# A change to a kernel

A Trainium2 kernel in raw Bass for eight cores. Each change is traced through the code before it is run; then its result is given, and at the end why.

## The inputs

The reference program's inputs, by name, type and shape, before any split over the cores:

~~~text
L0_attn_x: float32 [16, 2048, 1024]
L0_attn_ln1_w: float32 [1024]
L0_attn_ln1_b: float32 [1024]
L0_attn_in_proj_w: float32 [4256, 1024]
L0_attn_conv_w: float32 [2176, 4]
L0_attn_conv_b: float32 [2176]
L0_attn_dt_bias: float32 [32]
L0_attn_A_log: float32 [32]
L0_attn_D: float32 [32]
L0_attn_norm_w: float32 [2048]
L0_attn_out_proj_w: float32 [1024, 2048]
L0_attn_ln2_w: float32 [1024]
L0_attn_ln2_b: float32 [1024]
L0_attn_mlp_w1: float32 [4096, 1024]
L0_attn_mlp_b1: float32 [4096]
L0_attn_mlp_w2: float32 [1024, 4096]
L0_attn_mlp_b2: float32 [1024]
L0_ffn_W1: float32 [1024, 4096]
L0_ffn_b1: float32 [4096]
L0_ffn_quantum_phases: float32 [4096]
L0_ffn_quantum_weights_real: float32 [4096]
L0_ffn_quantum_weights_imag: float32 [4096]
L0_ffn_W2: float32 [4096, 1024]
L0_ffn_b2: float32 [1024]
~~~

## The kernel

This version passes the check below. Parts that the changes do not touch are left out, as marked.

~~~python
import math
import numpy as np
import concourse.bass as bass
import concourse.mybir as mybir
from concourse.bass_utils import run_bass_kernel_spmd
F32 = mybir.dt.float32
F16 = mybir.dt.float16
AF = mybir.ActivationFunctionType
ALU = mybir.AluOpType
D = 1024
DI = 2048
NPAIR = 16
DFF = 4096
LSEQ = 2048
T = 4096
TT = 512
NT = T // TT
EPS = 1e-5
NCORE = 8
NCH = 34
XW = 516
NSLOT = 5
KC = 32
KD = 40
MASKED = -30000.0
FLOOR = -85.0
OFF = {
    "bc": (27, 65, 66), "cx0": 63, "cxd": 33, "cxt": (18, 24, 35), "cxo": 49, "nip": 7,
    "cm": (-6, 14, 29, 43, 59), "sp": 25, "sc": 53, "de": 60, "we": 68, "tu": 87, "so": 114, "base": 4,
    "na": 7, "sa": 32, "sb": 26, "s0": 56, "out": 11, "gat": 17, "upd": 17, "gts": 20, "inn": -1, "dec": -3,
    "ln2": (37, 15, 13, 37, 76, 21), "lnm": (190, 6, 12, 426, 441, 15), "tot": (6, 0, 8),
    "rms": (270, 8, 22, 14, 20, 6), "bt": 125, "aff": 3, "p0": (18, 26, 34, 45),
}
PI_HI = 3.140625
PI_LO = math.pi - 3.140625
RND = 12582912.0
PCOL = {}
_c = 0
for _n, _w in [("ln1w", 8), ("ln1b", 8), ("ln2w", 8), ("ln2b", 8), ("b1", 32), ("b2", 8),
               ("th", 32), ("wr", 32), ("wi", 32), ("mb1", 32), ("mb2", 8), ("nw", 16),
               ("cw", 72), ("cb", 18), ("Dp", 16), ("dtb", 1), ("al", 1), ("lo", 1), ("nlo", 1)]:
    PCOL[_n] = (_c, _w)
    _c += _w
NPRM = _c
class Sem:
    def __init__(self, handle, name):
        self.h = handle
        self.name = name
        self.n = 0
class Prog:
    def __init__(self, nc):
        self.nc = nc
        self.q = {e: [] for e in ("pe", "act", "dve", "pool", "sp")}
        self.own = {e: self.sem("s_" + e) for e in ("pe", "act", "dve", "pool")}
        self.met = {}
    def sem(self, name):
        return Sem(self.nc.alloc_semaphore(name), name)
    def emit(self, e, fn, after=(), sem=None, amt=1, mark=True):
        need = {}
        for tok in after:
            if tok is None:
                continue
            s, v = tok
            if v > self.met.get((e, s.name), 0):
                need[s.name] = (s, v) if s.name not in need or need[s.name][1] < v else need[s.name]
        for s, v in need.values():
            self.met[(e, s.name)] = v
        tok = None
        if sem is None and mark:
            sem = self.own[e]
        if sem is not None:
# ... lines 72 to 74 left out
        return tok
    def dma(self, e, out, in_, after, sem):
        return self.emit(e, lambda g: g.dma_start(out=out, in_=in_), after, sem, 16)
    def finalize(self, blk):
        def runner(name):
            def body(eng):
                for waits, fn, sem, amt in self.q[name]:
                    for s, v in waits:
                        eng.wait_ge(s.h, v)
                    if fn is not None:
                        ins = fn(eng)
                        if sem is not None:
                            ins.then_inc(sem.h, amt)
            return body
# ... lines 89 to 91 left out
        blk.gpsimd(runner("pool"))
        blk.sync(runner("sp"))
class Ring:
    def __init__(self, items):
        self.items = items
        self.i = 0
        self.hold = [() for _ in items]
    def take(self):
        for _ in self.items:
            k = self.i
            self.i = (self.i + 1) % len(self.items)
            if self.hold[k] is not None:
                after = self.hold[k]
                self.hold[k] = None
                return k, self.items[k], after
        raise AssertionError("ring empty")
    def put(self, k, *toks):
        assert self.hold[k] is None
        self.hold[k] = toks
def build_program():
    nc = bass.Bass("TRN2", target_bir_lowering=False)
    dram = lambda n, sh, dt, k="Internal": nc.dram_tensor(n, sh, dt, kind=k).ap()
# ... lines 114 to 129 left out
    xd2 = dram("xd2", [128, 8 * T], F16)
    scr = dram("scr", [64, 512], F16)
    B = Prog(nc)
    sb = lambda n, sh, dt: nc.alloc_sbuf_tensor(n, sh, dt)
    actb = sb("actb", [128, 32 * TT], F16)
    zx = sb("zx", [128, 16 * TT + 18 * XW], F16)
    X = [sb(f"X{i}", [128, 8 * TT], F16) for i in range(4)]
    H = [sb(f"H{i}", [128, 8 * TT], F16) for i in range(2)]
    wslot = [sb(f"w{i}", [128, 2048], F16) for i in range(NSLOT)]
    L = sb("L", [128, 4096], F16)
    R = [sb(f"R{i}", [128, 512], F16) for i in range(2)]
    RE = [sb(f"RE{i}", [128, 512], F16) for i in range(2)]
    carry = sb("carry", [128, 2048], F16)
    hcb = [sb(f"hc{i}", [128, 512], F16) for i in range(2)]
    exd = [sb(f"exd{i}", [128, 512], F32) for i in range(3)]
    Gb = [sb(f"G{i}", [128, 1024], F16) for i in range(2)]
    Eb = [sb(f"E{i}", [128, 512], F16) for i in range(2)]
    Sm = sb("Sm", [128, 512], F32)
    BT2 = sb("BT2", [128, 4 * 192], F16)
    tok_dt = sb("tokdt", [128, 256], F32)
    dxb = [sb(f"dx{i}", [128, 4 * 192], F16) for i in range(2)]
    dxwb = [sb(f"dxw{i}", [128, 512], F16) for i in range(2)]
    ytb = [sb("yt0", [128, 512], F16)]
    mean = sb("mean", [128, 512], F32)
    rs = sb("rs", [128, 512], F32)
    r12 = sb("r12", [128, 512], F32)
    sqb = [sb(f"sq{i}", [128, 512], F16) for i in range(6)]
    xsb = [sb(f"xs{i}", [128, 512], F16) for i in range(2)]
    cvb = [sb(f"cv{i}", [128, 512], F32) for i in range(6)]
    rms = sb("rms", [128, 512], F32)
    xrb = [sb(f"xr{i}", [128, 512], F16) for i in range(2)]
    ones16 = sb("ones16", [128, 128], F16)
    iden16 = sb("iden16", [128, 128], F16)
    iden32 = sb("iden32", [64, 64], F32)
    tri = sb("tri", [128, 128], F16)
    prm = sb("prm", [128, NPRM], F32)
    prx = sb("prx", [128, 32 * 2 + 16], F32)
    sbar = sb("sbar", [128, 18 * 4], F16)
    dAb = sb("dA", [128, 64], F32)
    pbank = [nc.alloc_psum_tensor(f"pb{i}", [128, 512], F32) for i in range(8)]
    pf = [p[:, :] for p in pbank]
    ph = [p[:, :].bitcast(F16) for p in pbank]
    dense = Ring([0, 1, 2, 3])
    dering = Ring([4, 5, 6])
    tuy = Ring([7])
    P = lambda n, c=0: prm[:, PCOL[n][0] + c:PCOL[n][0] + c + 1]
    PW = lambda n: prm[:, PCOL[n][0]:PCOL[n][0] + PCOL[n][1]]
    px = lambda i, w=32: prx[:, 32 * i:32 * i + w]
    sbias, Kc = px(0), px(1)
    pxa, pxb, pxc, pxd = (rms[:, 32 * i:32 * i + 32] for i in range(4))
    hb2 = prx[:, 64:72]
    epsc = prx[:, 72:73]
    eps2c = prx[:, 73:74]
    onec = prx[:, 74:75]
    Aneg = prx[:, 75:76]
    zeroc = prx[:, 76:77]
    zc = lambda i: zx[:, i * TT:(i + 1) * TT]
    XS0 = 16 * TT
    xrow = lambda c, a, b: zx[:, XS0 + c * XW + a:XS0 + c * XW + b]
    xdat = lambda c: xrow(c, 4, XW)
    xs_all = zx[:, XS0:XS0 + 18 * XW].rearrange("p (c t) -> p c t", c=18)
    ch = lambda t, c: t[:, c * TT:(c + 1) * TT]
    def mm(out, lhsT, rhs, start, stop, after=(), mark=False, tp=None):
        return B.emit("pe", lambda e: e.matmul(out, lhsT, rhs, start=start, stop=stop, tile_position=tp),
                      after, mark=mark)
    def tr(out, in_, iden, after=(), mark=False):
        return B.emit("pe", lambda e: e.transpose(out, in_, iden), after, mark=mark)
    def act(out, in_, func, after=(), bias=0.0, scale=1.0):
        if func == AF.Copy or (func in (AF.Square, AF.Exp, AF.Silu) and isinstance(bias, float)):
            return B.emit("act", lambda e: e.activation(out, in_, func, scale=scale), after)
        return B.emit("act", lambda e: e.activation(out, in_, func, bias=bias, scale=scale), after)
    def ts(out, in_, s1, s2, o0, o1=None, after=()):
        if o1 is None:
            return B.emit("dve", lambda e: e.tensor_scalar(out, in_, s1, None, o0), after)
        return B.emit("dve", lambda e: e.tensor_scalar(out, in_, s1, s2, o0, o1), after)
    def tt(out, a, b, op, after=()):
        return B.emit("dve", lambda e: e.tensor_tensor(out, a, b, op), after)
    def stt(out, a, s, b, o0, o1, after=()):
        return B.emit("dve", lambda e: e.scalar_tensor_tensor(out, a, s, b, o0, o1), after)
    def cp(out, in_, after=(), eng="dve"):
        return B.emit(eng, lambda e: e.tensor_copy(out, in_), after)
    def fill(out, v, after=(), eng="dve"):
        return B.emit(eng, lambda e: e.memset(out, v), after)
    agenda = {}
    state = {"pos": 0}
    def at(pos, fn, *args):
        assert pos > state["pos"], (pos, state["pos"])
        agenda.setdefault(pos, []).append((fn, args))
    def tick():
        state["pos"] += 1
        for fn, args in agenda.pop(state["pos"], ()):
            fn(*args)
    g_c = B.sem("g_c")
    g_i = B.sem("g_i")
    y_c = B.sem("y_c")
    y_c2 = B.sem("y_c2")
    t_prm = B.dma("sp", prm[:, :], c_prm, (), y_c)
    t_cst = B.dma("sp", iden32[:, :], c_iden[0:64, 0:64], (), y_c2)
    B.dma("pool", iden16[:, :], c_iden, (), g_c)
    B.dma("pool", tri[:, :], c_tri, (), g_c)
    t_id16 = B.dma("pool", Eb[0][64:128, 0:256], c_blk, (), g_c)
    xsem = [B.sem(f"x_ld{i}") for i in range(4)]
    xfree = [()] * 4
    tok = {}
    def load_x(key, t, src, slot):
        assert xfree[slot] is not None
        tok[key] = B.dma("pool", X[slot][:, :], src, xfree[slot], xsem[slot])
        xfree[slot] = None
    ttile = lambda d, t: d[:, t * 8 * TT:(t + 1) * 8 * TT]
    stage = [actb[:, i * 8192:(i + 1) * 8192].bitcast(F32) for i in range(2)]
    xst = [B.sem(f"x_st{i}") for i in range(16)]
    t_xst = {}
    for tl in range(2):
        for c in range(8):
            t_xst[(tl, c)] = B.dma("sp", ch(stage[tl], c), ch(ttile(xin, tl), c), (), xst[tl * 8 + c])
    v_ones = fill(ones16[:, :], 1.0)
    t_still = fill(BT2[:, :], 0.0)
    fill(epsc, EPS)
    fill(eps2c, EPS * EPS)
    fill(onec, 1.0)
    fill(zeroc, 0.0)
    t_zero = fill(carry[:, :], 0.0)
    fill(sbar[:, :], 0.0)
    t_low = fill(xrow(16, 0, XW)[0:64, :], 0.0)
    for buf in dxb:
        fill(buf[:, :], 0.0)
    t = ts(pxa, PW("th"), 1.0 / math.pi, RND, ALU.mult, ALU.add, (t_prm,))
    t = ts(pxa, pxa, -RND, None, ALU.add, after=(t,))
    t = stt(pxb, pxa, -PI_HI, PW("th"), ALU.mult, ALU.add, (t,))
    t = stt(pxb, pxa, -PI_LO, pxb, ALU.mult, ALU.add, (t,))
    t_r = t
    a1 = act(pxc, pxb, AF.Sin, (t_r,), scale=0.5)
    a2 = act(pxd, pxb, AF.Sin, scale=1.0)
    a3 = act(Aneg, P("al"), AF.Exp, (t_prm, t))
    t = stt(sbias, PW("b1"), 0.1, pxb, ALU.mult, ALU.add, (t,))
    t = tt(pxa, pxc, pxc, ALU.mult, (a1,))
    t = ts(pxa, pxa, -2.0, 1.0, ALU.mult, ALU.add, (t,))
    t = tt(pxa, pxa, PW("wr"), ALU.mult, (t,))
    t2 = tt(pxc, pxd, PW("wi"), ALU.mult, (a2,))
    t = tt(pxa, pxa, pxc, ALU.add, (t2,))
    t = stt(Kc, pxa, 0.1, PW("wi"), ALU.mult, ALU.mult, (t,))
    ts(Aneg, Aneg, -1.0, None, ALU.mult, after=(a3,))
    t_prep = ts(hb2, PW("b2"), 0.5, None, ALU.mult)
    NUNIT = {"f1": 16, "f2": 16, "ip": 17, "op": 8, "m1": 16, "m2": 16}
    phases = [("F", 1, (0, 1)), ("F", 1, (2, 3)), ("F", 1, (4, 5)), ("IP", 0),
              ("F", 1, (6,)), ("F", 1, (7,))]
    for p in range(NT):
        phases.append(("OP", p))
        phases.append(("IP", p + 1) if p + 1 < NT else ("F", 2, (0,)))
        phases.append(("M", p))
    phases += [("F", 2, (1, 2)), ("F", 2, (3, 4)), ("F", 2, (5, 6)), ("F", 2, (7,))]
    units = []
    start = {}
    n = 0
    for phs in phases:
        start[phs] = n
        if phs[0] == "F":
            ks = ("f1", "f2")
            n += 512 * len(phs[2])
        elif phs[0] == "M":
            ks = ("m1", "m2")
# ... lines 291 to 305 left out
    def load_unit(after):
# ... lines 307 to 312 left out
        if i < NSLOT:
            after = (t_xst[(0, 7)] if i < 2 else t_xst[(1, 2 * i - 1)],)
        cols = min(2048, wsrc[k].shape[1] - u * 2048)
        sl = wslot[s][:, 0:cols]
        part = slice(u * 2048, u * 2048 + cols)
        if (k, u) in incache:
            loaded[i] = B.dma("sp", sl, cache[k][:, part], tuple(after) + tuple(incache[(k, u)]), wsem[s])
        else:
            loaded[i] = B.dma("pool", sl, wsrc[k][:, part], after, wcsem[s])
            incache[(k, u)] = (B.dma("sp", cache[k][:, part], sl, (loaded[i],), wbsem[s]),)
    def unit(k, u):
        i = wstate["use"]
        assert units[i] == (k, u), (units[i], k, u)
        wstate["use"] += 1
        return wslot[i % NSLOT], loaded[i], i
    def unit_done(i, t_pe):
        k, u = units[i]
        after = [t_pe]
        if i < 32:
            after += list(incache[(k, u)])
        load_unit(after)
# ... lines 334 to 337 left out
    def cast_job(k, a, b):
        s = csem[cast_i[0] % 2]
        cast_i[0] += 1
        t_c = B.dma("pool", cache[k][:, a:b], wsrc[k][:, a:b], ((s, s.n),) if s.n else (), s)
        for u in range(a // 2048, (b + 2047) // 2048):
            incache[(k, u)] = incache.get((k, u), ()) + (t_c,)
    jobs = []
    for k in ("ip", "m1", "m2"):
        tot = wsrc[k].shape[1]
        jobs += [(k, a, min(a + 4096, tot)) for a in range(0, tot, 4096)]
    for j, job in enumerate(jobs):
        at(1030 + 112 * j if j < 17 else 3370 + 125 * (j - 17), cast_job, *job)
    def decay_constants():
        t = t_id16
        for k in range(2):
            t = fill(RE[k][:, :], 0.0, (t,), "pool")
            t = fill(R[k][:, :], 0.0, (t,), "pool")
            B.dma("pool", R[k][KC:KD, :], c_neg, (t,), g_i)
            t = cp(R[k][64:128, :].rearrange("p (c t) -> p c t", c=4),
                   Eb[0][64:128, 128:256].unsqueeze(1).to_broadcast([64, 4, 128]), (t,), "pool")
        t = fill(L[:, :], 0.0, (t,), "pool")
        t_blk = cp(L[64:128, :].rearrange("p (h s) -> p h s", h=32),
                   Eb[0][64:128, 0:128].unsqueeze(1).to_broadcast([64, 32, 128]), (t,), "pool")
        tok["ind"] = B.dma("pool", L[0:KD, :], c_ind, (t_blk,), g_i)
    at(850, decay_constants)
    opst = Ring([0, 1])
# ... lines 364 to 366 left out
    def op_load(j):
        a = j * 512
        k, _, after = opst.take()
        t_l = B.dma("pool", exd[k][:, :], wsrc["op"][:, a:a + 512], after, opsem[k])
        opo[j] = (k, t_l)
    def op_scale(j):
        a = j * 512
        k, t_l = opo[j]
        kc0 = (a // 128) % 16
        nwb = prm[:, PCOL["nw"][0] + kc0:PCOL["nw"][0] + kc0 + 4].unsqueeze(2).to_broadcast([128, 4, 128])
        t_v = tt(Gb[k][:, 0:512].rearrange("p (k m) -> p k m", k=4),
                 exd[k][:, :].rearrange("p (k m) -> p k m", k=4), nwb, ALU.mult,
                 (t_l, (opwb[k], opwb[k].n) if opwb[k].n else None))
        opst.put(k, t_v)
        t_w = B.dma("pool", cache["op"][:, a:a + 512], Gb[k][:, 0:512], (t_v,), opwb[k])
        u = a // 2048
        incache[("op", u)] = incache.get(("op", u), ()) + (t_w,)
# ... lines 384 to 388 left out
    rqr = sqr
    cvr = Ring(cvb)
    tmpr = lntr = cvr
    xrr = Ring(xrb)
    hfree = [(), ()]
    def ln_stats(key, src, ready, pos, d, ring, lag, tot=4, groups=((0, 1, 2, 3), (4, 5, 6, 7)), later=False):
        st = {}
        def square(c, g):
            k, buf, af = sqr.take()
            st[c] = (k, buf, act(buf[:, :], ch(src, c), AF.Square, af + (tok[ready(c)],)))
            if c == g[0]:
                st["x", g] = (None, ch(src, c), tok[ready(c)])
            elif c == g[1]:
                k, buf, af = xsr.take()
                st["x", g] = (k, buf[:, :], tt(buf[:, :], ch(src, c - 1), ch(src, c), ALU.add,
                                            af + (tok[ready(c - 1)], tok[ready(c)])))
            else:
                k, buf, t_x = st["x", g]
                st["x", g] = (k, buf, tt(buf, buf, ch(src, c), ALU.add, (t_x, tok[ready(c)])))
        def fold(c, g):
            if c > g[0]:
                k, buf, t_s = st["sum", g]
                kn, bn, t_a = st[c]
                t_s = tt(buf[:, :], buf[:, :], bn[:, :], ALU.add, (t_s, t_a))
                sqr.put(kn, t_s)
                st["sum", g] = (k, buf, t_s)
            else:
                st["sum", g] = st[c]
            st["last", g] = c
        def total(g):
# ... lines 419 to 425 left out
            kx, bx, t_x = st["x", g]
            k, buf, t_s = st["sum", g]
            st["ts"] = mm(pf[bs], ones16[:, :], bx, first, last, (afs if first else ()) + (t_x, v_ones), mark=True)
            st["tq"] = mm(pf[bq], ones16[:, :], buf[:, :], first, last, (afq if first else ()) + (t_s,), mark=True)
            if kx is not None:
                xsr.put(kx, st["ts"])
            sqr.put(k, st["tq"])
        for g in groups:
            for c in g:
                at(pos + c * d, square, c, g)
                at(pos + c * d + lag, fold, c, g)
            at(pos + g[-1] * d + lag + tot, total, g)
        def moments():
            ks, bs, _ = st["s"]
            kq, bq, _ = st["q"]
            assert not lnfree["held"]
            lnfree["held"] = True
            t_m = ts(mean[:, :], pf[bs], 1.0 / D, None, ALU.mult, after=(st["ts"],) + lnfree["m"])
            ring.put(ks, t_m)
            t_2 = tt(r12[:, :], mean[:, :], mean[:, :], ALU.mult, (t_m,) + lnfree["r"])
            t_v = stt(r12[:, :], pf[bq], 1.0 / D, r12[:, :], ALU.mult, ALU.subtract, (st["tq"], t_2))
            ring.put(kq, t_v)
            st["var"] = t_v
        if not later:
            at(pos + 7 * d + lag + tot + 1, moments)
        def roots(both):
            t_a = act(rs[:, :], r12[:, :], AF.Ln, (st["var"], t_prep) + lnfree["m"], bias=epsc)
            t_b = act(r12[:, :], r12[:, :], AF.Ln, bias=eps2c, scale=1.0 + EPS) if both else None
            t_a = act(rs[:, :], rs[:, :], AF.Exp, (t_a,), scale=-0.5)
            lnfree["r"] = (t_a,)
            tok[key] = (t_a,)
            if both:
                t_b = act(r12[:, :], r12[:, :], AF.Exp, (t_b,), scale=-0.5)
                tok[key] = (t_a, t_b)
        return (moments, roots) if later else roots
    lnfree = {"m": (), "r": (), "held": False}
    def ln_apply(key, src, kind, hi, pos, d, aff=None):
        st = {}
        out = H[hi]
        def affine(c, k, buf, t_2):
            tok[(key, "h", c)] = act(ch(out, c), buf[:, :], AF.Identity, (t_2,) + st["hf"],
                                     bias=P(aff + "b", c), scale=P(aff + "w", c))
            lntr.put(k, tok[(key, "h", c)])
        def part(c):
# ... lines 470 to 476 left out
            if c > 0:
# ... lines 478 to 482 left out
                else:
                    t_2 = tt(buf[:, :], buf[:, :], (r12 if kind == 1 else rs)[:, :], ALU.mult, (t_1, st.get("u")))
                    at(state["pos"] + OFF["aff"], affine, c - 1, k, buf, t_2)
            if kind == 1 and c < 8:
                k, buf, t_1 = st[c]
                st["u"] = tok[(key, "u", c)] = tt(ch(src, c), buf[:, :], rs[:, :], ALU.mult, (t_1,))
            if c == 8:
                lnfree["m"] = (t_2,)
                lnfree["held"] = False
        for c in range(9):
            at(pos + c * d, part, c)
    strm = vtrm = cvr
    stsem = [B.sem(f"st{i}") for i in range(4)]
    osem = [B.sem(f"xo{i}") for i in range(6)]
    x2sem = [B.sem(f"x2_{i}") for i in range(2)]
    def f_phase(stage, tiles):
        pend = []
        def relu(item):
            ti, fc, k, buf, t_v = item
            dst = (actb[:, :], zx[:, 0:32 * TT])[ti][:, fc * TT:(fc + 1) * TT]
            t_r = ts(dst, buf[:, :], P("b1", fc), 0.0, ALU.add, ALU.max, (t_v,))
            vtrm.put(k, t_r)
            tok[("act", ti, fc)] = t_r
# ... lines 506 to 509 left out
        for a, b, ti, tl in ((a, b, ti, tl) for a, b in zip(edges, edges[1:]) for ti, tl in enumerate(tiles)):
            for fcs in ((0, 1, 2, 3), (4,), (5,), (6,), (7,)) if opening and a == 0 else [(fc,) for fc in range(a, b)]:
# ... lines 512 to 525 left out
                for fc in fcs:
# ... lines 527 to 530 left out
                    ks, sbuf, af = strm.take()
                    t_s = act(sbuf[:, :], pf[bk], AF.Sin, af + (t_pe, t_prep), bias=sbias[:, fc:fc + 1], scale=0.1)
                    kv, vbuf, af = vtrm.take()
                    t_v = stt(vbuf[:, :], sbuf[:, :], Kc[:, fc:fc + 1], pf[bk], ALU.mult, ALU.add, af + (t_s,))
                    strm.put(ks, t_v)
                    dense.put(kb, t_v)
# ... lines 537 to 542 left out
        for dc in range(8):
            ua = unit("f2", 2 * dc)
            ub = unit("f2", 2 * dc + 1)
            for ti, tl in enumerate(tiles):
# ... lines 547 to 560 left out
                kt, tb, af = tmpr.take()
                t_a = act(tb[:, :], pf[bk], AF.Identity, af + (t_pe, t_prep), bias=hb2[:, dc:dc + 1], scale=0.5)
                dense.put(kb, t_a)
                if stage == 1:
                    t_v = tt(ch(X[slot], dc), tb[:, :], ch(X[slot], dc), ALU.add, (t_a,))
                    tmpr.put(kt, t_v)
                    if dc == 7:
                        tok[("xd1", tl)] = B.dma("pool", ttile(xd1, tl), X[slot][:, :], (t_v,), stsem[slot])
                        xfree[slot] = (tok[("xd1", tl)],)
                else:
                    t_v = tt(tb[:, :], tb[:, :], ch(X[slot], dc), ALU.add, (t_a,))
                    o = tl * 8 * TT + dc * TT
                    t_o = B.dma("pool", xout[:, o:o + TT], tb[:, :], (t_v,), osem[kt])
                    tmpr.put(kt, t_o)
                    if dc == 7:
# ... lines 576 to 580 left out
    def ln_f(stage, tl, hi, pos, apos, d=6, da=6, ring=dering):
        f_h[(stage, tl)] = hi
        slot = f_x(stage, tl)
        key = ("lnf", stage, tl)
        roots = ln_stats(key, X[slot], lambda c: ("x", stage, tl), pos, d, ring, 9, OFF["tot"][2])
        at(pos + 7 * d + 20 + OFF["tot"][2], roots, False)
        ln_apply(key, X[slot], 0, hi, apos, da)
    sdone = {"pe": (), "dve": (), "act": ()}
    scsem = B.sem("scr_st")
    llsem = B.sem("scr_ld")
    ipt = {}
    def ip_phase(p):
        for g in range(NCH):
# ... lines 594 to 596 left out
            for kc in range(8):
                o = (g % 2) * 1024 + kc * 128
                t_pe = mm(pf[bk], wb[:, o:o + 128], ch(H[1], kc), kc == 0, kc == 7,
                          (af + (t_w,) if kc == 0 else ()) + (tok[(("lnm", p), "h", kc)],),
                          mark=(kc == 7))
                tick()
            if g % 2 == 1 or g == NCH - 1:
                unit_done(ui, t_pe)
            if g == 0:
                t_e = ts(exd[0][0:64, :], pf[bk][0:64, :], P("dtb")[0:64, :], 80.0, ALU.add, ALU.min,
                         (t_pe,) + sdone["act"])
                ipt["dtr"] = t_e
                t_b = act(xdat(16)[64:128, :], pf[bk][64:128, :], AF.Copy, (t_pe,) + sdone["dve"])
                ipt[("raw", 16)] = t_b
            elif g < 18:
                c = 17 if g == 1 else g - 2
                t_e = act(xdat(c), pf[bk], AF.Copy, (t_pe,) + sdone["dve"])
                ipt[("raw", c)] = t_e
            else:
# ... lines 616 to 619 left out
    def conv(chunks, pos, taps, out):
        st = {}
        rows = lambda c: slice(64, 128) if c == 16 else slice(0, 128)
        def tap0():
            for c in chunks:
                k, buf, af = cvr.take()
                w = rows(c)
                t_a = act(buf[w, :], xrow(c, 1, 513)[w, :], AF.Copy, af + (ipt["tail"], ipt[("raw", c)]),
                          scale=P("cw", c * 4)[w, :])
                st[c] = (k, buf, t_a)
                ipt[("tailout", c)] = cp(sbar[:, c * 4:c * 4 + 3], xrow(c, 513, 516),
                                         (ipt[("raw", c)], ipt["tail"], t_low), "pool")
        def tap(j):
            for c in chunks:
                k, buf, t_1 = st[c]
                w = rows(c)
                st[c] = (k, buf, stt(buf[w, :], xrow(c, 1 + j, 513 + j)[w, :], P("cw", c * 4 + j)[w, :], buf[w, :],
                                     ALU.mult, ALU.add, (t_1,)))
        def silu():
            for c in chunks:
                k, buf, t_1 = st[c]
                w = rows(c)
                t_a = act(xdat(c)[w, :], buf[w, :], AF.Silu, (t_1, ipt[("tailout", c)]), bias=P("cb", c)[w, :])
                cvr.put(k, t_a)
                ipt[("xs", c)] = t_a
        assert pos <= min(taps) and max(taps) <= out
        at(pos, tap0)
        for j in range(3):
            at(taps[j], tap, j + 1)
        at(out, silu)
    def ip_side(p, slots):
        i0 = start[("IP", p)]
        def begin():
            last = ipt.get(("tailout", 15))
            for key in [x for x in ipt if x != "opdone"]:
                del ipt[key]
            if p % 4 == 0:
                ipt["tail"] = fill(xs_all[:, :, 1:4], 0.0, sdone["pe"] + sdone["dve"])
                if p > 0:
                    t_c = fill(carry[:, :], 0.0, sdone["pe"] + tuple(tok[("carry", i)] for i in range(NPAIR)))
                    for i in range(NPAIR):
                        tok[("carry", i)] = t_c
            else:
                ipt["tail"] = cp(xs_all[:, :, 1:4], sbar[:, :].rearrange("p (c t) -> p c t", c=18)[:, :, 0:3],
                                 sdone["pe"] + sdone["dve"] + (last,))
        at(i0 + 1, begin)
        b0, b1, b2 = OFF["bc"]
        conv((16, 17), i0 + b0, (i0 + b1,) * 3, i0 + b2)
        for j in range(OFF["nip"]):
            q = i0 + OFF["cx0"] + OFF["cxd"] * j
            conv((2 * j, 2 * j + 1), q, tuple(q + x for x in OFF["cxt"]), q + OFF["cxo"])
        f, x, y, z, g = OFF["cm"]
        for c in range(2 * OFF["nip"], 16):
            q = slots[c - 9]
            conv((c,), q + f, (q + x, q + y, q + z), q + g)
        dtv, wv, cum = exd[0], exd[1], exd[2]
        hi16 = Gb[0][0:64, 0:512]
        def softplus():
            t_a = act(dtv[0:64, :], dtv[0:64, :], AF.Exp, (ipt["dtr"],))
            ipt["dt"] = act(dtv[0:64, :], dtv[0:64, :], AF.Ln, (t_a,), bias=onec[0:64, :])
        def scans():
            t_a = ts(wv[0:64, :], dtv[0:64, :], Aneg[0:64, :], FLOOR, ALU.mult, ALU.max, (ipt["dt"],))
            for c in range(4):
                s = slice(c * 128, (c + 1) * 128)
                t_s = B.emit("dve", lambda e, s=s: e.tensor_tensor_scan(
                    cum[0:64, s], wv[0:64, s], zeroc[0:64, :].to_broadcast([64, 128]), 0.0, ALU.add, ALU.add), (t_a,))
            t_h = cp(hi16, cum[0:64, :], (t_s, incache[("op", 7)][-1], incache[("op", 7)][-2]) + sdone["pe"])
            c3 = cum[0:64, :].rearrange("p (c t) -> p c t", c=4)
            ipt["cq"] = tt(wv[0:64, :].rearrange("p (c t) -> p c t", c=4),
                           c3[:, :, 127:128].to_broadcast([64, 4, 128]), c3, ALU.subtract, (t_s,))
            for k in range(2):
                rows = slice(32 * k, 32 * k + 32)
                t_k = stt(R[k][0:32, :], hi16[rows, :], P("nlo")[rows, :], cum[rows, :], ALU.mult, ALU.add,
                          (t_h, tok["ind"]) + sdone["pe"])
                ipt["R"] = cp(RE[k][0:32, :], R[k][0:32, :], (t_k,))
                ipt["scr"] = B.dma("sp", scr[rows, :], R[k][0:32, :], (ipt["R"],), scsem)
        def spread():
            src = scr.rearrange("(k m h) (c s) -> m c k h s", k=2, m=2, c=4)
            for m in range(2):
                dst = L[KC + 4 * m:KC + 4 * m + 4, :].rearrange("c (k h s) -> c k h s", k=2, h=16)
                for k in range(2):
                    ipt["L"] = B.dma("sp", dst[:, k], src[m, :, k], (ipt["scr"], tok["ind"]) + sdone["pe"], llsem)
        def decay():
            ipt["cqe"] = act(wv[0:64, :], wv[0:64, :], AF.Exp, (ipt["cq"],), scale=P("lo")[0:64, :])
        def weights():
            ipt["w"] = tt(wv[0:64, :], wv[0:64, :], dtv[0:64, :], ALU.mult, (ipt["cqe"], ipt["dt"]))
        def turn():
            k, bk, af = tuy.take()
            for c in range(4):
                t_p = tr(pf[bk][:, c * 64:(c + 1) * 64], wv[0:64, c * 128:(c + 1) * 128], iden32[0:64, 0:64],
                         af + (ipt["w"], t_cst), mark=(c == 3))
            ipt["tok"] = cp(tok_dt[:, :], pf[bk][:, 0:256], (t_p,) + sdone["dve"])
            tuy.put(k, ipt["tok"])
        def scores():
            k, bk, af = tuy.take()
            for c in range(4):
                o = c * 128
                t_p = mm(pf[bk][:, o:o + 128], xrow(16, 4 + o, 132 + o)[64:128, :], xrow(17, 4 + o, 132 + o)[64:128, :],
                         True, True, af + (ipt[("xs", 16)], ipt[("xs", 17)]), mark=(c == 3))
            t_v = tt(Sm[:, :].rearrange("p (c t) -> p c t", c=4), pf[bk].rearrange("p (c t) -> p c t", c=4),
                     tri[:, :].unsqueeze(1).to_broadcast([128, 4, 128]), ALU.mult, (t_p, t_id16))
            tuy.put(k, t_v)
            ipt["Sm"] = t_v
        def turn_b():
            k, bk, af = tuy.take()
            for c in range(4):
                o = c * 128
                t_p = tr(ph[bk][:, o:o + 64], xrow(16, 4 + o, 132 + o)[64:128, :], iden16[64:128, 64:128],
                         af + (t_id16,), mark=(c == 3))
            t_v = cp(BT2[:, :].rearrange("p (c x) -> p c x", c=4)[:, :, 0:64],
                     ph[bk][:, 0:512].rearrange("p (c x) -> p c x", c=4)[:, :, 0:64], (t_p,) + sdone["pe"])
            t_v = cp(BT2[:, :].rearrange("p (c x) -> p c x", c=4)[:, :, 128:192],
                     ph[bk][:, 0:512].rearrange("p (c x) -> p c x", c=4)[:, :, 0:64], (t_p,) + sdone["pe"])
            tuy.put(k, t_v)
            ipt["BT2"] = t_v
        at(i0 + OFF["sp"], softplus)
        at(i0 + OFF["sc"], scans)
        at(i0 + OFF["sc"] + 60, spread)
        at(i0 + OFF["de"], decay)
        at(i0 + OFF["we"], weights)
        at(i0 + OFF["tu"], turn)
        at(i0 + OFF["so"], scores)
        at(i0 + OFF["bt"], turn_b)
    exr = Ring(exd)
    Gr = Ring(Gb)
    Er = Ring(Eb)
    dxr = Ring(dxb)
    dxwr = Ring(dxwb)
    hcr = Ring(hcb)
    ytr = Ring(ytb)
    def padded(buf):
        v = buf[:, :].rearrange("p (c x) -> p c x", c=4)
        return v.rearrange("p c (h f) -> p c h f", f=64)[:, :, 0:3:2, :]
    def ssd_side(p, slots):
        ps = [dict() for _ in range(NPAIR)]
        def turn_x(i):
            s = ps[i]
            k, bk, af = tuy.take()
            for c in range(4):
                t_p = tr(ph[bk][:, c * 128:(c + 1) * 128], xrow(i, 4 + c * 128, 132 + c * 128), iden16[:, :],
                         af + (ipt[("xs", i)],), mark=(c == 3))
            pt = ph[bk][:, 0:512].rearrange("p (c h f) -> p c h f", c=4, h=2)
            t3 = tok_dt[:, :].rearrange("p (c h) -> p c h", c=4)
            kd, dx, afd = dxr.take()
            kw, dxw, afw = dxwr.take()
            for (o, buf, afx, nm) in ((0, padded(dx), afd, "dx"),
                                      (16, dxw[:, :].rearrange("p (c h f) -> p c h f", c=4, h=2), afw, "dxw")):
                o += 2 * i + 16 * (i // 8)
                sc = t3[:, :, o:o + 2].unsqueeze(3).to_broadcast([128, 4, 2, 64])
                s[nm] = tt(buf, pt, sc, ALU.mult, (t_p, ipt["tok"]) + afx)
            tuy.put(k, s["dxw"])
            s["dxb"] = (kd, dx)
            s["dxwb"] = (kw, dxw)
        def decays(i):
            s = ps[i]
            s["ex"] = []
            for j in range(2):
                h = 2 * i + j
                k, bk, af = dering.take()
                t_p = mm(pf[bk], L[:, h * 128:(h + 1) * 128], R[i // 8][:, :], True, True,
                         af + (ipt["L"], ipt["R"], tok["ind"]), mark=True)
                ke, ex, afe = exr.take()
                t_a = act(ex[:, :], pf[bk], AF.Exp, (t_p,) + afe)
                dering.put(k, t_a)
                s["ex"].append((ke, ex, t_a))
        def decay_in(i):
            s = ps[i]
            k, bk, af = dering.take()
            t_p = mm(pf[bk], L[:, i * 256 + 64:i * 256 + 192], RE[i // 8][:, :], True, True, af, mark=True)
            ke, eb, afe = Er.take()
            t_a = act(eb[:, :], pf[bk], AF.Exp, (t_p,) + afe)
            s["dA"] = act(dAb[:, 4 * i:4 * i + 4], pf[bk].rearrange("p (c t) -> p c t", c=4)[:, :, 127], AF.Exp)
            dering.put(k, s["dA"])
            s["E"] = (ke, eb, t_a)
        def gates(i):
            s = ps[i]
            kg, gb, afg = Gr.take()
            for j in range(2):
                ke, ex, t_a = s["ex"][j]
                s["G"] = stt(gb[:, j * 512:(j + 1) * 512], ex[:, :], 1.0, Sm[:, :], ALU.min, ALU.mult,
                             (t_a, ipt["Sm"]) + afg)
                exr.put(ke, s["G"])
            s["Gb"] = (kg, gb)
            ke, eb, t_a = s["E"]
            s["C"] = tt(eb[:, :], eb[:, :], xdat(17), ALU.mult, (t_a, ipt[("xs", 17)]))
        def update(i):
            s = ps[i]
            k, bk, af = tuy.take()
            kw, dxw = s["dxwb"]
            for c in range(4):
                for j in range(2):
                    o = c * 128 + j * 64
                    t_p = mm(pf[bk][:, o:o + 64], BT2[:, c * 192 + j * 64:c * 192 + j * 64 + 128],
                             dxw[:, o:o + 64], True, True, af + (s["dxw"], ipt["BT2"]), mark=(c == 3 and j == 1))
            dxwr.put(kw, t_p)
            kh, hb, afh = hcr.take()
            s["H"] = [carry[:, i * 128:(i + 1) * 128]] + [hb[:, c * 128:(c + 1) * 128] for c in range(4)]
            t_h = s["h0"] = tok.get(("carry", i), t_zero)
            for c in range(4):
                t_h = stt(s["H"][c + 1], s["H"][c], dAb[:, 4 * i + c:4 * i + c + 1], pf[bk][:, c * 128:(c + 1) * 128],
                          ALU.mult, ALU.add, (t_p, s["dA"], t_h) + afh)
                if c == 2:
                    s["h3"] = t_h
            s["h4"] = t_h
            tuy.put(k, t_h)
            s["hc"] = kh
        def outputs(i):
            s = ps[i]
            k, bk, af = tuy.take()
            kd, dx = s["dxb"]
            kg, gb = s["Gb"]
            ke, eb, _ = s["E"]
            for c in range(4):
                o = c * 128
                mm(pf[bk][:, o:o + 128], s["H"][c], eb[:, o:o + 128], True, False, af + (s["C"], s["h3"], s["h0"]))
                for j in range(2):
                    t_p = mm(pf[bk][:, o:o + 128], dx[:, c * 192 + 64 * j:c * 192 + 64 * j + 128],
                             gb[:, 512 * j + o:512 * j + o + 128], False, j == 1, (s["G"], s["dx"]),
                             mark=(c == 3 and j == 1))
            Er.put(ke, t_p)
            Gr.put(kg, t_p)
            dxr.put(kd, t_p)
            tok[("carry", i)] = cp(s["H"][0], s["H"][4], (t_p, s["h4"]), "pool")
            hcr.put(s["hc"], tok[("carry", i)])
            ky, yb, _ = ytr.take()
            t_y = stt(yb[:, :], xdat(i), P("Dp", i), pf[bk], ALU.mult, ALU.add, (t_p,))
            tuy.put(k, t_y)
            s["y"] = (ky, yb, t_y)
        def gate(i):
            s = ps[i]
            ky, yb, t_y = s["y"]
            t_g = tt(zc(i), yb[:, :], zc(i), ALU.mult, (t_y, ipt[("z", i)]))
            ytr.put(ky)
            tok[("g", p, i)] = t_g
            if i == NPAIR - 1:
                sdone["dve"] = (t_g,)
                sdone["pe"] = ((B.own["pe"], B.own["pe"].n),)
                sdone["act"] = ((B.own["act"], B.own["act"].n), t_g)
        o_out, o_gat, o_upd, o_gts = OFF["p0"] if p == 0 else (OFF["out"], OFF["gat"], OFF["upd"], OFF["gts"])
        for i in range(NPAIR + 1):
            b = slots[i]
            if i < NPAIR:
                at(b, turn_x, i)
                at(b + OFF["dec"], decays, i)
                at(b + OFF["inn"], decay_in, i)
            if i > 0:
                at(b + o_out, outputs, i - 1)
# ... lines 867 to 870 left out
    def rms_side(p, slots, pos):
# ... lines 872 to 874 left out
        def square(i):
            k, buf, af = rqr.take()
            st[i] = (k, buf, act(buf[:, :], zc(i), AF.Square, af + (tok[("g", p, i)],)))
        def total(i):
            g = group[i]
            if i == g[0]:
                st["sum"] = st[i]
            else:
                k, buf, t_s = st["sum"]
                kn, bn, t_a = st[i]
                t_s = tt(buf[:, :], buf[:, :], bn[:, :], ALU.add, (t_s, t_a))
                rqr.put(kn, t_s)
                st["sum"] = (k, buf, t_s)
            st["sums", i] = st["sum"]
        def add(i):
            g = group[i]
            if g is groups[0]:
                st["b"] = dense.take()
            k, buf, t_s = st["sums", i]
            kb, bk, af = st["b"]
            t_p = mm(pf[bk], ones16[:, :], buf[:, :], g is groups[0], g is groups[-1],
                     (af if g is groups[0] else ()) + (t_s,), mark=True)
            rqr.put(k, t_p)
            st["t"] = t_p
            st["last"] = i
        q = pos
        for i in range(NPAIR):
            q = max(q + OFF["rms"][1], slots[i + 1] + (OFF["p0"][1] + 6 if p == 0 else OFF["rms"][2]))
            at(q, square, i)
            at(q + OFF["rms"][3], total, i)
            if i == group[i][-1]:
                at(q + OFF["rms"][3] + OFF["rms"][5], add, i)
        def root():
            assert st["last"] == NPAIR - 1
            kb, bk, _ = st["b"]
            t_a = act(rms[:, :], pf[bk], AF.Ln, (st["t"], t_prep), bias=epsc, scale=1.0 / DI)
            dense.put(kb, t_a)
            tok[("rms", p)] = act(rms[:, :], rms[:, :], AF.Exp, (t_a,), scale=-0.5)
        at(q + OFF["rms"][4], root)
        return q + 15
    def op_phase(p):
        slot = m_x(p)
        for dc in range(8):
# ... lines 918 to 924 left out
            kt, tb, af = tmpr.take()
            t_1 = tt(tb[:, :], pf[bk], rms[:, :], ALU.mult, (t_pe, tok[("rms", p)]) + af)
            dense.put(kb, t_1)
            t_2 = tt(ch(X[slot], dc), tb[:, :], ch(X[slot], dc), ALU.add, (t_1, tok[(("lnm", p), "u", dc)]))
            tmpr.put(kt, t_2)
            tok[("v", p, dc)] = t_2
        ipt["opdone"] = (t_pe,)
    xrsem = [B.sem(f"xr{i}") for i in range(2)]
    def m_phase(p):
        slot = m_x(p)
        for fc in range(32):
# ... lines 936 to 938 left out
            for kc in range(8):
                o = (fc % 2) * 1024 + kc * 128
                t_pe = mm(pf[bk], wb[:, o:o + 128], ch(H[0], kc), kc == 0, kc == 7,
                          (af + (t_w,) if kc == 0 else ()) + (tok[(("ln2", p), "h", kc)],), mark=(kc == 7))
                tick()
            if fc % 2 == 1:
                unit_done(ui, t_pe)
            t_a = act(ch(actb, fc), pf[bk], AF.Gelu, (t_pe,), bias=P("mb1", fc))
            dense.put(kb, t_a)
            tok[("act", 0, fc)] = t_a
        hfree[0] = (t_pe,)
        xq = {}
        def fetch(dc):
            k, buf, af = xrr.take()
            o = p * 8 * TT + dc * TT
            xq[dc] = (k, buf, B.dma("pool", buf[:, :], xd1[:, o:o + TT], af + (tok[("xd1", p)],), xrsem[k]))
        fetch(0)
        for dc in range(8):
# ... lines 957 to 968 left out
            kt, tb, af = tmpr.take()
            t_1 = stt(tb[:, :], pf[bk], P("mb2", dc), ch(X[slot], dc), ALU.add, ALU.add,
                      (t_pe, tok[("v", p, dc)]) + af)
            dense.put(kb, t_1)
            k, buf, t_x = xq[dc]
            t_2 = tt(buf[:, :], tb[:, :], buf[:, :], ALU.add, (t_1, t_x))
            tmpr.put(kt, t_2)
            o = p * 8 * TT + dc * TT
            t_s = B.dma("pool", xd2[:, o:o + TT], buf[:, :], (t_2,), x2sem[k])
            xrr.put(k, t_s)
            tok[("xd2", p)] = tok.get(("xd2", p), ()) + (t_s,)
        xfree[slot] = (t_1,)
    def x1_again(p):
        xfree_s = m_x(p)
        assert xfree[xfree_s] is not None
        tok[("x1", p)] = B.dma("pool", X[xfree_s][:, :], ttile(xd1, p), xfree[xfree_s] + (tok[("xd1", p)],), xsem[xfree_s])
        xfree[xfree_s] = None
    def x2_load(tl):
        s = f_x(2, tl)
        assert xfree[s] is not None
        tok[("x", 2, tl)] = B.dma("pool", X[s][:, :], ttile(xd2, tl), xfree[s] + tok[("xd2", tl)], xsem[s])
        xfree[s] = None
    def ln_m(p, pos, rpos, apos):
        key = ("lnm", p)
        d, lag, da = OFF["lnm"][1], OFF["lnm"][2], OFF["lnm"][5]
        roots = ln_stats(key, X[m_x(p)], lambda c: ("x1", p), pos, d, dering, lag, OFF["tot"][0])
        at(rpos, roots, True)
        ln_apply(key, X[m_x(p)], 1, 1, apos, da, "ln1")
    lp = start[("F", 1, (0, 1))]
    f_h[(1, 0)], f_h[(1, 1)] = 0, 1
    def keep_running(n):
        for _ in range(n):
            mm(pf[3], ones16[:, :], BT2[:, 0:512], True, True, (v_ones, t_still))
# ... lines 1002 to 1091 left out
def pack_w(wm):
    nk = wm.shape[0] // 128
    nm = wm.shape[1] // 128
    return np.ascontiguousarray(wm.reshape(nk, 128, nm, 128).transpose(1, 2, 0, 3).reshape(128, -1), dtype=np.float32)
def fm_vec(v, nch):
    return np.asarray(v, np.float32).reshape(nch, 128).T
def make_inputs(I):
# ... lines 1099 to 1107 left out
    def put(n, a):
        o, wd = PCOL[n]
        prm[:, o:o + wd] = a
# ... lines 1111 to 1119 left out
    twice = lambda v: np.tile(np.concatenate([v[0:16], v[0:16], v[16:32], v[16:32]], 0), (2, 1))
# ... lines 1121 to 1148 left out
def unpack_out(res):
    outs = []
    for c in range(NCORE):
        o = np.asarray(res[c]["xout"]).reshape(128, NT, 8, TT).transpose(1, 3, 2, 0)
        outs.append(o.reshape(2, LSEQ, D))
    return np.concatenate(outs, 0).astype(np.float32)
def kernel(**inputs):
    in_maps = make_inputs(inputs)
    nc = build_program()
    res = run_bass_kernel_spmd(nc, in_maps, core_ids=list(range(NCORE)))
    return unpack_out(res.results)
~~~

## The check

Each version is built for the chip and then run in the instruction-level simulator with its race detector on. The run must end, and the outputs must be finite and agree with the reference within bounds. A version can fail by a data race, a semaphore race, a deadlock, NaN or inf, wrong values, a read of memory that it has not written, or a refusal by the build. The simulator fills memory that was never written with NaN and refuses most reads of bytes that still belong to an earlier tile.

## Change 1, to the kernel above

~~~diff
--- before.py
+++ after.py
@@ -24,6 +24,7 @@
 KD = 40
 MASKED = -30000.0
 FLOOR = -85.0
+TINY = 1e-30
 OFF = {
     "bc": (27, 65, 66), "cx0": 63, "cxd": 33, "cxt": (18, 24, 35), "cxo": 49, "nip": 7,
     "cm": (-6, 14, 29, 43, 59), "sp": 25, "sc": 53, "de": 60, "we": 68, "tu": 87, "so": 114, "base": 4,
@@ -183,6 +184,7 @@
     onec = prx[:, 74:75]
     Aneg = prx[:, 75:76]
     zeroc = prx[:, 76:77]
+    tinyc = prx[:, 77:78]
     zc = lambda i: zx[:, i * TT:(i + 1) * TT]
     XS0 = 16 * TT
     xrow = lambda c, a, b: zx[:, XS0 + c * XW + a:XS0 + c * XW + b]
@@ -248,6 +250,7 @@
     fill(eps2c, EPS * EPS)
     fill(onec, 1.0)
     fill(zeroc, 0.0)
+    fill(tinyc, TINY)
     t_zero = fill(carry[:, :], 0.0)
     fill(sbar[:, :], 0.0)
     t_low = fill(xrow(16, 0, XW)[0:64, :], 0.0)
@@ -677,6 +680,8 @@
         def softplus():
             t_a = act(dtv[0:64, :], dtv[0:64, :], AF.Exp, (ipt["dtr"],))
             ipt["dt"] = act(dtv[0:64, :], dtv[0:64, :], AF.Ln, (t_a,), bias=onec[0:64, :])
+            k, buf, af = cvr.take()
+            ipt["lnd"] = (k, buf, act(buf[0:64, :], dtv[0:64, :], AF.Ln, af + (ipt["dt"], t_prep), bias=tinyc[0:64, :]))
         def scans():
             t_a = ts(wv[0:64, :], dtv[0:64, :], Aneg[0:64, :], FLOOR, ALU.mult, ALU.max, (ipt["dt"],))
             for c in range(4):
@@ -692,7 +697,13 @@
                 t_k = stt(R[k][0:32, :], hi16[rows, :], P("nlo")[rows, :], cum[rows, :], ALU.mult, ALU.add,
                           (t_h, tok["ind"]) + sdone["pe"])
                 ipt["R"] = cp(RE[k][0:32, :], R[k][0:32, :], (t_k,))
-                ipt["scr"] = B.dma("sp", scr[rows, :], R[k][0:32, :], (ipt["R"],), scsem)
+            k, buf, t_l = ipt["lnd"]
+            src_hi, src_lo = Gb[0][0:64, 512:1024], Gb[1][0:64, 0:512]
+            t_d = tt(buf[0:64, :], cum[0:64, :], buf[0:64, :], ALU.subtract, (t_s, t_l))
+            t_k = cp(src_hi, buf[0:64, :], (t_d, t_h))
+            t_k = stt(src_lo, src_hi, P("nlo")[0:64, :], buf[0:64, :], ALU.mult, ALU.add, (t_k,))
+            cvr.put(k, t_k)
+            ipt["scr"] = B.dma("sp", scr[0:64, :], src_lo, (t_k,), scsem)
         def spread():
             src = scr.rearrange("(k m h) (c s) -> m c k h s", k=2, m=2, c=4)
             for m in range(2):
@@ -762,12 +773,11 @@
             t3 = tok_dt[:, :].rearrange("p (c h) -> p c h", c=4)
             kd, dx, afd = dxr.take()
             kw, dxw, afw = dxwr.take()
-            for (o, buf, afx, nm) in ((0, padded(dx), afd, "dx"),
-                                      (16, dxw[:, :].rearrange("p (c h f) -> p c h f", c=4, h=2), afw, "dxw")):
-                o += 2 * i + 16 * (i // 8)
-                sc = t3[:, :, o:o + 2].unsqueeze(3).to_broadcast([128, 4, 2, 64])
-                s[nm] = tt(buf, pt, sc, ALU.mult, (t_p, ipt["tok"]) + afx)
-            tuy.put(k, s["dxw"])
+            o = 16 + 2 * i + 16 * (i // 8)
+            sc = t3[:, :, o:o + 2].unsqueeze(3).to_broadcast([128, 4, 2, 64])
+            s["dxw"] = tt(dxw[:, :].rearrange("p (c h f) -> p c h f", c=4, h=2), pt, sc, ALU.mult, (t_p, ipt["tok"]) + afw)
+            s["dx"] = act(padded(dx), pt, AF.Copy, (t_p,) + afd)
+            tuy.put(k, s["dxw"], s["dx"])
             s["dxb"] = (kd, dx)
             s["dxwb"] = (kw, dxw)
         def decays(i):
@@ -796,8 +806,8 @@
             kg, gb, afg = Gr.take()
             for j in range(2):
                 ke, ex, t_a = s["ex"][j]
-                s["G"] = stt(gb[:, j * 512:(j + 1) * 512], ex[:, :], 1.0, Sm[:, :], ALU.min, ALU.mult,
-                             (t_a, ipt["Sm"]) + afg)
+                s["G"] = tt(gb[:, j * 512:(j + 1) * 512], ex[:, :], Sm[:, :], ALU.mult,
+                            (t_a, ipt["Sm"], ipt["scr"]) + afg)
                 exr.put(ke, s["G"])
             s["Gb"] = (kg, gb)
             ke, eb, t_a = s["E"]
~~~

### Trace

1. The diff, in order:
   - `TINY`, `tinyc = prx[:, 77:78]` and `fill(tinyc, TINY)` add one column of `prx`.
   - `softplus` takes a `cvr` buffer and writes `ln(dt + 1e-30)` into rows 0:64 with ACT.
   - `scans` drops two `scr` DMAs. It adds three DVE operations through `cvr`, `Gb[0][0:64, 512:1024]` and `Gb[1][0:64, 0:512]`, then one 64-row DMA on `scsem`.
   - `turn_x` keeps `dxw` on DVE and makes `dx` an unscaled ACT Copy from the same bank. `tuy.put` now carries both tokens.
   - `gates` replaces `stt(min 1.0, mult Sm)` with `tt(mult Sm)` and also waits on `ipt["scr"]`.

2. Is column 77 free? `prx` has 32*2+16 = 80 columns. Columns 64:72 are `hb2` and 72 to 76 are the constants, so 77 is unused. The fill is on DVE before `t_prep`, and the new Ln waits on `t_prep`. It is therefore written before its first read.

3. Can the extra `cvr.take()` find the ring empty? The ring has 6 buffers. `lnd` is held from i0+25 to i0+53. The pair (16,17) takes two at i0+27 and holds them to i0+66, which makes three. The next pair starts at i0+63, after `cvr.put(k, t_k)`. The conv pairs are 33 ticks apart and held for 49, so they reach four later anyway. The ln2 offsets start statistics at 37, but the squares use `sqr`. Parts of `ln_apply` and `ip_phase` are left out, but no printed line fills the other three buffers in this window.

4. Is the log term ordered? ACT writes `buf` after `af`, `ipt["dt"]` and `t_prep`. DVE reads it with `(t_s, t_l)`. The cast waits on `t_d`, the stt waits on the cast, and the ring token is that stt. The three new DVE operations are chained by tokens, as the Trainium skill's page on VectorE requires, because its DRAIN does not make a same-engine read-after-write safe.

5. Who owns the two `Gb` pieces?
   - In the first tile, `op_scale` used columns 0:512 of both buffers. `t_h` waits on `incache[("op", 7)][-1]` and `[-2]`. Unit 7 is jobs 28 to 31, and the last two of them alternate between the buffers, so `Gb[1]` is covered.
   - In later tiles, PE reads of both `Gb` are covered by `sdone["pe"]` on `t_h`. The cast comes after `t_h`.
   - The SP DMA then reads `src_lo`. The next writer is `gates`, which now waits on `ipt["scr"]`. `ipt["Sm"]` is read at the same place, so the key has the same lifetime.
   
   This closes.

6. Do the `scr` rows still fit? The rearrange `(k m h)` gives row = 32k + 16m + h. The old code wrote rows 0:32 and 32:64 in two DMAs, and the new one writes 0:64 in one. With `nlo` at 0 on m=0 rows the result is the fp16 high part. With -1 on m=1 rows it is the remainder. The values inside `make_inputs` are left out, but `R` is built by the same formula and `twice` duplicates each 16-row half.
   - `scsem` rises by 16 per tile instead of 32, and the token comes from `emit`, partly left out. `spread` waits on that token.
   - Rewriting `scr` while old loads read it is excluded. PE waited on `ipt["L"]` before using `L`, and DVE waited on `sdone["pe"]`.

7. Do `exd` reads stay ahead of their overwrite? `cum` is read by `t_d`, and `dtv` by the new Ln. A decay Exp waits on a matmul that waits on `ipt["L"]`, which follows `ipt["scr"]`, `t_k`, `t_d` and `t_l`. Both reads are finished.

8. Is the mathematics the same? The exponent was cum_t - cum_s. It is now cum_t - cum_s + ln dt_s, because L carries cum - ln dt and `c_neg` supplies the minus. Scaling moves from `dx` into G. `dxw` still uses `o = 16 + 2*i + 16*(i//8)`, the exp-weighted column, so the carried state is unchanged. `RE` comes from `R[k][0:32, :]` and is zero at rows KC:KD, so `decay_in` does not see the new term.

9. Can the removed `min` let infinity through? Masking above the diagonal comes from the 64 block rows, whose contents are left out. An entry at s = t+1 that is not masked has an exponent up to 85 + ln dt_s. The fp32 Exp overflows near 88.7. With dt near the clamp of 80, ln dt is 4.38 and the sum 89.4 gives inf, and inf times the zero in `Sm` is NaN. That requires dt above about 40 on a floored step. For ordinary dt the value is finite and the zero removes it. It is possible on extreme data and is not established.

10. `turn_x` has a new engine. Is the ACT write of `dx` ordered after the DVE zero fill of `dxb`? ACT has waited on `t_prep` already, a DVE token later than those fills. For the reader, `outputs` waits on `s["dx"]`. For reuse, `dxr.put(kd, t_p)` feeds `afd`. A fp16 PSUM read by ACT into SBUF is legal, since reads allow any dtype.

11. What orders the two readers of the bank? The bank is 7, from `tuy = Ring([7])`.
    - DVE: `s["dxw"] = tt(..., pt, sc, ALU.mult, (t_p, ipt["tok"]) + afw)`.
    - ACT: `s["dx"] = act(padded(dx), pt, AF.Copy, (t_p,) + afd)`.
    
    Both have `pt` = `ph[bk][:, 0:512]`, which is 1024 bytes in all 128 partitions. At i=0, `ipt["tok"]` is already met and `afd` is empty or old, so both are released by the same `t_p`. The same holds at i=8 and at i=15, where `afd` is an earlier PE token. Neither carries the other's token. `tuy.put(k, s["dxw"], s["dx"])` orders only the next user of the bank.

12. Is read against read harmless? The Trainium skill's page on PSUM says no. A ScalarE read with a VectorE read in one bank and one 32-partition quadrant raises `PSUM_COLLISION` and returns wrong data. All four quadrants are shared here.
    - For comparison, `ip_phase` at g == 0 lets DVE read rows 0:64 and ACT rows 64:128 of one bank. Those are different quadrants, which the same page allows.
    - The f1 path reads one bank from both engines, but its stt waits on `t_s`.
    - Before the change, both reads in `turn_x` were on DVE, so this overlap is new.

13. Weighing. The `Gb`, `scr`, `cvr` and `exd` accesses close. The overflow of step 9 depends on data. The unordered pair on bank 7 occurs in each of 16 pairs of each tile and first at i=0 of tile 0, before any output. The forecast is a PSUM bank conflict between ACT and DVE. The doubt is whether the detector treats two reads as a conflict.

Verdict before the run: it fails with a data race (chance of passing: 40 in 100).

### Result

The version failed with a data race.

~~~text
PsumBankConflict: PSUM bank conflict (core 0): DVE READ(pb7) and the earlier Activation READ(pb7) both use PSUM bank 7, partitions 0-31, and nothing orders them: the earlier instruction is Activation instruction #404 and engine DVE is only synchronized with Activation instructions through #394.
Prior Instruction I-23081 : ACT Activation out=[dt.float16@dx0_set:[[768, 128], [192, 4], [128, 2], [1, 64]]] in=[dt.float16@pb7_set:[[1024, 128], [1, 512]], 0, 1, 0] func=ActivationFunctionType.Copy  update:S[s_act]++1
Current Instruction I-29722 : DVE TensorTensor out=[dt.float16@dxw0_set:[[512, 128], [1, 512]]] in=[dt.float16@pb7_set:[[1024, 128], [1, 512]], dt.float32@tokdt_set+16:[[256, 128], [64, 4], [1, 2], [0, 64]]] op=AluOpType.mult  update:S[s_dve]++1
~~~

## Trying a fix

Steps 11 and 12 found it. The ACT Copy into `dx0` and the DVE multiply into `dxw0` both read `pb7`, released by one `t_p`; DVE has synchronized with Activation only through #394, not #404. The two reads need one order, so the Copy must wait on `s["dxw"]`.

~~~diff
--- before.py
+++ after.py
@@ -777,5 +777,5 @@
             sc = t3[:, :, o:o + 2].unsqueeze(3).to_broadcast([128, 4, 2, 64])
             s["dxw"] = tt(dxw[:, :].rearrange("p (c h f) -> p c h f", c=4, h=2), pt, sc, ALU.mult, (t_p, ipt["tok"]) + afw)
-            s["dx"] = act(padded(dx), pt, AF.Copy, (t_p,) + afd)
+            s["dx"] = act(padded(dx), pt, AF.Copy, (t_p, s["dxw"]) + afd)
             tuy.put(k, s["dxw"], s["dx"])
             s["dxb"] = (kd, dx)
~~~

`s["dxw"]` is emitted just before the Copy, so ACT reads bank 7 only after DVE has finished, in all 16 pairs of each tile. The added wait names an earlier instruction and depends on nothing later, so it closes no cycle. `tuy.put` still holds both tokens for the next user of the bank. What remains is the data-dependent overflow of step 9 and the precision of the new log term, which the first failure may have hidden. Chance of passing: 82 in 100.

The patched version passed the check.

The pass confirms that one wait between the two readers clears the conflict, and that neither the overflow of step 9 nor the precision of the log term broke the check on its inputs; the patched version was not run on a chip. The wait cures the fault. Either order of the two reads would do; this one makes ACT, from the Copy on, wait for the DVE multiply and for the DVE work counted before it. It gives up their overlap and keeps the whole change. No other printed place shows the same slip.

## Why change 1 failed

The deciding rule is in the message and on the Trainium skill's PSUM page: two engines in one bank and quadrant conflict, reads against reads included. The page measured `PSUM_COLLISION` and mostly wrong reader data where such reads overlap, so a chip could return wrong values too; this kernel was not run on one. Before the change both products ran on DVE, in one queue.

The trace in hindsight. Steps 11 and 12 decided it, and they hold. Step 13 placed the fault at i=0, which the offset 16 of `tokdt_set+16` confirms; the message does not print the tile. The doubt in step 13, whether two reads count, is settled: they do. Step 9's overflow did not show: the patched version passed with `ALU.min` still removed, so the check's inputs do not reach it. More extreme data stays open, since the block rows that do the masking are not printed. Step 3 rested partly on left-out lines, and the version was built and run without an empty ring.

To carry over. When one of two reads of a PSUM tile moves to another engine, check for a token between the two readers, not only from the producer to each and from both to the bank's next user. The order may also come through other instructions. Reads of one bank and quadrant by two different engines conflict when nothing orders them; reads in different quadrants need no order.
